# A change to a kernel

A Trainium2 kernel in raw Bass. Each change is traced through the code before it is run; then its result is given, and at the end why.

## The inputs

From the reference program:

~~~python
kernel_name = 'mk_gnn_preln_d1_gnn_r64_b75b6d'
_drawn_inputs = setup_inputs
def setup_inputs(seed: int=0):
    np.random.seed(seed)
    _w = jnp.asarray
    def _rec_inputs():
        import jax
        import jax.numpy as jnp
        _gk = jax.random.key(seed)
        x = -0.000202 + 1 * jax.random.normal(jax.random.fold_in(_gk, 1), (100000, 128), jnp.float32)
        src = jax.random.randint(jax.random.fold_in(_gk, 2), (50000,), 0, 100000, jnp.int32)
        dst = jax.random.randint(jax.random.fold_in(_gk, 3), (50000,), 0, 100000, jnp.int32)
        _o = jnp.argsort(dst, stable=True)
        src = src[_o]
        dst = dst[_o]
        edge_type_4 = jax.random.randint(jax.random.fold_in(_gk, 12), (50000,), 0, 4, jnp.int32)
        return (x, src, dst, edge_type_4)
    x, src, dst, edge_type_4 = _rec_inputs()
    def _L0_gnn_setup():
        import jax, jax.numpy as jnp
        import numpy as np
        N_NODES = 50000
        N_EDGES = 10000
        HIDDEN = 128
        EDGE_TYPES = 4
        key = jax.random.key(seed)
        ks = jax.random.split(key, 12)
        H, T = (HIDDEN, EDGE_TYPES)
        s1 = 1.0 / np.sqrt(2 * H)
        s2 = 1.0 / np.sqrt(H)
        return {'x': jax.random.normal(ks[0], (N_NODES, H), dtype=jnp.float32), 'edge_index': jax.random.randint(ks[1], (2, N_EDGES), 0, N_NODES, dtype=jnp.int64), 'edge_type': jax.random.randint(ks[2], (N_EDGES,), 0, T, dtype=jnp.int64), 'W1': jax.random.uniform(ks[3], (T, 2 * H, H), jnp.float32, -s1, s1), 'b1': jax.random.uniform(ks[4], (T, H), jnp.float32, -s1, s1), 'W2': jax.random.uniform(ks[5], (T, H, H), jnp.float32, -s2, s2), 'b2': jax.random.uniform(ks[6], (T, H), jnp.float32, -s2, s2), 'W_ih': jax.random.uniform(ks[7], (3 * H, H), jnp.float32, -s2, s2), 'W_hh': jax.random.uniform(ks[8], (3 * H, H), jnp.float32, -s2, s2), 'b_ih': jax.random.uniform(ks[9], (3 * H,), jnp.float32, -s2, s2), 'b_hh': jax.random.uniform(ks[10], (3 * H,), jnp.float32, -s2, s2)}
    _L0_gnn_all = _L0_gnn_setup()
    _L0_gnn_in = {k: v for k, v in _L0_gnn_all.items() if k in ('W1', 'b1', 'W2', 'b2', 'W_ih', 'W_hh', 'b_ih', 'b_hh')}
    del _L0_gnn_all
    return {'x': x, 'src': src, 'dst': dst, 'edge_type_4': edge_type_4, 'L0_gnn_W1': _L0_gnn_in['W1'], 'L0_gnn_b1': _L0_gnn_in['b1'], 'L0_gnn_W2': _L0_gnn_in['W2'], 'L0_gnn_b2': _L0_gnn_in['b2'], 'L0_gnn_W_ih': _L0_gnn_in['W_ih'], 'L0_gnn_W_hh': _L0_gnn_in['W_hh'], 'L0_gnn_b_ih': _L0_gnn_in['b_ih'], 'L0_gnn_b_hh': _L0_gnn_in['b_hh']}
def setup_inputs(seed=0):
    import zlib
    import numpy as np
    out = dict(_drawn_inputs(seed))
    spreads = {}
    factors = {'L0_gnn_b1': 27.024, 'L0_gnn_b2': 6.062, 'L0_gnn_b_hh': 4.909, 'L0_gnn_b_ih': 2.683}
    for name, (base, spread) in spreads.items():
        noise = np.random.default_rng([zlib.crc32(name.encode()), seed]).standard_normal(out[name].shape)
        drawn = base * np.exp(spread * noise) if base else spread * noise
        out[name] = jnp.asarray(drawn.astype(out[name].dtype))
    for name, factor in factors.items():
        out[name] = (out[name] * factor).astype(out[name].dtype)
    return out
~~~

## The kernel

This version passes the check below. Parts that the changes do not touch are left out, as marked.

~~~python
from contextlib import ExitStack
import concourse.bass as bass
from concourse import mybir
F32 = mybir.dt.float32
F32R = mybir.dt.float32r
I32 = mybir.dt.int32
ALU = mybir.AluOpType
ACT = mybir.ActivationFunctionType
AX_X = mybir.AxisListType.X
P = 128
D = 128
TYPES = 4
TILES = 4
GROUP = TILES * P
HALF = GROUP // 2
WIN = 64
EPS = 1e-5
RSQRT_SEED = 0x5F3759DF
CAP_TILES = 102
CAP = CAP_TILES * P
UNITS = 2 * CAP_TILES
PITCH = 272
ROW = 2 * D + 1
TAG = 2 * D
UNROLL = 8
HEAD = 32
LAG = 20
AHEAD = 7
MARGIN = 10
LEAD = 9
LN_COLS = 32
LN_LINKS = 16
def groups_of(rows):
    return -(-rows // GROUP)
def due(value):
    return not isinstance(value, int) or value > 0
def within(g, count):
    return not isinstance(g, int) or 0 <= g < count
def uses(g, slot, ring, inc):
    return (g - slot) * (inc // ring) + inc
def pipeline(eng, last, loop_end, step):
    for i in range(0, HEAD):
        step(i, i % UNROLL)
    with eng.Fori(HEAD, loop_end - UNROLL + 1, UNROLL) as i:
        for j in range(UNROLL):
            step(i + j, j)
    for i in range(loop_end, last + 1):
        step(i, i % UNROLL)
def gnn_layer(nc, x, edge_rows, dst_cols, dst_flat, types, W1, b1, W2, b2, WihT, WhhT, b_ih, b_hh, out):
    NODES = x.shape[0]
    NG = groups_of(NODES)
    EG = edge_rows.shape[1]
    ECOLS = EG * TILES
    EROWS = ECOLS * P
    SCATTERS = ECOLS // 2
    BOUNDS = 2 * NG
    BP = BOUNDS // 4
    LAST = NG - 1 + LAG + 2
    LOOP_END = (SCATTERS - LEAD) // UNROLL * UNROLL
    CHECKED = (ECOLS - 1 - TILES - MARGIN) // TILES + 1
    JUNK = TYPES * CAP
    lists = nc.dram_tensor("lists", (JUNK + EROWS, 2), I32, kind="Internal").ap()
    DENSE = TYPES * CAP
    MROWS = DENSE + NG * GROUP
    messages = nc.dram_tensor("messages", (MROWS, PITCH), F32, kind="Internal").ap()
    node_sums = nc.dram_tensor("node_sums", (NG * GROUP + P, D), F32, kind="Internal").ap()
    starts_dram = nc.dram_tensor("starts", (P * 16,), I32, kind="Internal").ap()
    ctx = ExitStack()
    with ctx:
        def sb(name, shape, dt=F32):
            return ctx.enter_context(nc.sbuf_tensor(name, shape, dt))
        def sem(name):
            return ctx.enter_context(nc.semaphore(name))
# ... lines 74 to 106 left out
        before = sb("before", [P, TYPES, ECOLS + 1])
        stage = sb("stage", [P, UNROLL, 2, 3], I32)
        rows_now = sb("rows_now", [P, UNROLL, 2, 2], I32)
# ... lines 110 to 133 left out
        e_msg = sb("e_msg", [P, UNROLL, 2, 260], F32R)
# ... lines 135 to 148 left out
        n_x = sb("n_x", [P, UNROLL, GROUP])
# ... lines 150 to 164 left out
        n_out = sb("n_out", [P, 4, GROUP])
        def borrow(buffer, at, width):
            return buffer.rearrange("p r w -> p (r w)")[:, at:at + width]
# ... lines 168 to 208 left out
        bank = [ctx.enter_context(nc.psum_tensor(f"bank{b}", [P, GROUP], F32)) for b in range(8)]
# ... lines 210 to 266 left out
        l_scattered = [sem(f"l_scattered{s}") for s in range(UNROLL)]
        l_loaded = [sem(f"l_loaded{s}") for s in range(UNROLL)]
        e_gathered = [sem(f"e_gathered{s}") for s in range(UNROLL)]
        e_stored = [sem(f"e_stored{s}") for s in range(UNROLL)]
        ln_ops = sem("ln_ops")
        n_stats = sem("n_stats")
        e_tagged = sem("e_tagged")
# ... lines 274 to 280 left out
        e_low = sem("e_low")
        n_loaded = [sem(f"n_loaded{s}") for s in range(UNROLL)]
        n_windowed = [sem(f"n_windowed{s}") for s in range(4)]
        n_stored = [sem(f"n_stored{s}") for s in range(4)]
        n_normed = sem("n_normed")
        n_turned = sem("n_turned")
        n_xhed = sem("n_xhed")
        n_reled = sem("n_reled")
        n_seled = sem("n_seled")
        n_summed = sem("n_summed")
# ... lines 291 to 304 left out
        n_eed = sem("n_eed")
        n_back = sem("n_back")
        n_outed = sem("n_outed")
        N_WEIGHTS = 8
        N_SPLITS = 3
        NODE_TILES = NG * TILES
        LN_LAST = max(UNITS, NG - 1 + LAG - 8)
        LN_END = LN_LAST
        GENERAL_STEP = 14
        block = ctx.enter_context(nc.Block())
        TAIL = NODES - (NG - 1) * GROUP
        parts = [(k, min(P, TAIL - k * P)) for k in range(TILES) if TAIL > k * P]
        def list_rows(q, pair_):
            first = bass.ds((q - pair_) * (P // 2) + 2 * pair_ * CAP, P) if not isinstance(q, int) else \
                slice(q // 2 * P + 2 * pair_ * CAP, q // 2 * P + 2 * pair_ * CAP + P)
            second = bass.ds((q - pair_) * (P // 2) + (2 * pair_ + 1) * CAP, P) if not isinstance(q, int) else \
                slice(q // 2 * P + (2 * pair_ + 1) * CAP, q // 2 * P + (2 * pair_ + 1) * CAP + P)
            return first, second
        def scatters_before(i):
            return min(i + LEAD, LEAD - 2 + 2 * i)
        @block.sync
        def _(sp):
            for k in range(TILES):
                rows = min(P, ECOLS - k * P)
                sp.dma_start(type_rows[0:rows, k, :], types[0, k * P * P:(k * P + rows) * P]
                             .rearrange("(c p) -> c p", p=P)).then_inc(s_types, 16)
            sp.dma_start(dst_i[:], dst_cols).then_inc(s_dst, 16)
            sp.dma_start(edge_cols, edge_rows).then_inc(s_edges, 16)
            sp.wait_ge(s_zeroed, 1)
            sp.dma_start(lists[0:TYPES * CAP, :].rearrange("(p c) k -> p (c k)", p=P), zeros).then_inc(s_cleared, 16)
            sp.dma_start(w1[:], W1.rearrange("t (k p) o -> p t k o", p=P)).then_inc(s_weights, 16)
            sp.dma_start(w2[:], W2.rearrange("t p o -> p t o")).then_inc(s_weights, 16)
            sp.dma_start(wih[:], WihT).then_inc(s_weights, 16)
            sp.dma_start(whh[:], WhhT).then_inc(s_weights, 16)
            sp.dma_start(bih[:], b_ih).then_inc(s_weights, 16)
            sp.dma_start(bhh[:], b_hh).then_inc(s_weights, 16)
            sp.dma_start(b1_cols[:], b1.rearrange("t p -> p t"), allow_slow_non_contiguous=True).then_inc(s_weights, 16)
            sp.dma_start(b2_two[:], b2.rearrange("(a t) o -> a (t o)", a=1).to_broadcast([2, TYPES * D])
                         ).then_inc(s_weights, 16)
            sp.dma_start(last_i, dst_cols[P - 1:P, :].to_broadcast([P, ECOLS])).then_inc(s_last, 16)
            def load_rows(q, m):
                first, second = list_rows(q, m % 2)
                sp.dma_start(rows_now[:, m % UNROLL, 0, :], lists[first, :]).then_inc(l_loaded[m % UNROLL], 16)
                w = q - 2 - LAG + 2
                if within(w, NG) and due(w - 3):
                    sp.wait_ge(n_summed, w - 3)
                sp.dma_start(rows_now[:, m % UNROLL, 1, :], lists[second, :]).then_inc(l_loaded[m % UNROLL], 16)
            def wait_scatters(first, last):
                for u in range(first, last):
                    sp.wait_ge(l_scattered[u % UNROLL], uses(u, u % UNROLL, UNROLL, 32))
            wait_scatters(0, 4)
            load_rows(0, 0)
            load_rows(1, 1)
            for n in range(2):
                sp.dma_start(pairs[:, n, :], dst_flat[n:n + EROWS].rearrange("(p c) -> p c", p=P)
                             ).then_inc(s_pairs, 16)
            def load_x(g, s):
                if isinstance(g, int) and g == NG - 1:
                    for k, rows in parts:
                        sp.dma_start(n_x[0:rows, s, k * D:(k + 1) * D],
                                     x[g * GROUP + k * P:g * GROUP + k * P + rows, :]).then_inc(n_loaded[s], 16)
                else:
                    sp.dma_start(n_x[:, s, :].rearrange("p (k d) -> p k d", k=TILES),
                                 x[bass.ds(g * GROUP, GROUP), :].rearrange("(k p) d -> p k d", p=P)
                                 ).then_inc(n_loaded[s], 16)
            def starts_and_general(i):
                if i == 7:
                    sp.wait_ge(s_starts_i, 1)
                    sp.dma_start(starts_dram.rearrange("(p c) -> p c", p=P), starts_i[:]).then_inc(s_starts_out, 16)
                    sp.wait_ge(s_starts_out, 16)
                    for n in range(2):
                        sp.dma_start(starts_two[:, n, :], starts_dram[4 * n:4 * n + 16 * BP]
                                     .rearrange("(p c) -> p c", p=BP)).then_inc(s_starts_two, 16)
                    sp.dma_start(starts[:], starts_dram[0:4 * BOUNDS].rearrange("(a n) -> a n", a=1)
                                 ).then_inc(s_starts, 16)
                if i == GENERAL_STEP:
                    sp.wait_ge(s_general, 1)
                    with sp.If(sp.value_load(general[:], min_val=0, max_val=1) > 0):
                        sp.wait_ge(g_blank, 1)
                        with sp.Fori(0, NODE_TILES) as n:
                            sp.dma_start(node_sums[bass.ds(n * P, P), :], g_zero).then_inc(g_cleared, 16)
                        sp.dma_start(node_sums[NG * GROUP:NG * GROUP + P, :], g_zero).then_inc(g_cleared, 16)
                        sp.wait_ge(g_scattered, 16 * ECOLS)
                        sp.dma_start(g_row_in, node_sums[0:P, :]).then_inc(g_loaded, 16)
                        with sp.Fori(0, NODE_TILES) as n:
                            sp.wait_ge(g_split, n + 1)
                            sp.dma_start(messages[bass.ds(n * P + DENSE, P), 0:ROW],
                                         g_row_out[:, 0:ROW]).then_inc(g_stored, 16)
                            sp.wait_ge(g_stored, 16 * n + 16)
                            sp.dma_start(g_row_in, node_sums[bass.ds(n * P + P, P), :]).then_inc(g_loaded, 16)
                        sp.wait_ge(g_starts, 1)
                    sp.wait_ge(s_starts, 16)
            def step(i, m):
                g = i - LAG + 9
                if within(g, NG):
                    if due(g - 7):
                        sp.wait_ge(n_xhed, g - 7)
                    load_x(g, (m - LAG + 9) % UNROLL)
                q, s = i - 10, (m - 10) % UNROLL
                if within(q, UNITS):
                    sp.wait_ge(e_low, q + 1)
                    first, second = list_rows(q, m % 2)
                    sp.dma_start(messages[first, 0:ROW], e_msg[:, s, 0, 0:ROW].bitcast(F32)).then_inc(e_stored[s], 16)
                    if within(i + 2, UNITS) and due(i - 5):
                        sp.wait_ge(e_tagged, i - 5)
                    sp.dma_start(messages[second, 0:ROW], e_msg[:, s, 1, 0:ROW].bitcast(F32)).then_inc(e_stored[s], 16)
                elif within(i + 2, UNITS) and due(i - 5):
                    sp.wait_ge(e_tagged, i - 5)
                q = i + 2
                if within(q, UNITS):
                    if isinstance(i, int):
                        known = 4 if i == 0 else min(scatters_before(i - 1), SCATTERS)
                        wait_scatters(known, min(scatters_before(i), SCATTERS))
                    else:
                        u, s = i + LEAD - 1, (m + LEAD - 1) % UNROLL
                        sp.wait_ge(l_scattered[s], uses(u, s, UNROLL, 32))
                    load_rows(q, m + 2)
                if isinstance(i, int):
                    starts_and_general(i)
                g, s = i - LAG - 2, (m - LAG - 2) % 4
                if within(g, NG):
                    sp.wait_ge(n_outed, g + 1)
                    if isinstance(g, int) and g == NG - 1:
                        for k, rows in parts:
                            sp.dma_start(out[g * GROUP + k * P:g * GROUP + k * P + rows, :],
                                         n_out[0:rows, s, k * D:(k + 1) * D]).then_inc(n_stored[s], 16)
                    else:
                        sp.dma_start(out[bass.ds(g * GROUP, GROUP), :].rearrange("(k p) d -> p k d", p=P),
                                     n_out[:, s, :].rearrange("p (k d) -> p k d", k=TILES)
                                     ).then_inc(n_stored[s], 16)
                g, s = i - LAG + 2, (m - LAG + 2) % 4
                if within(g, NG):
                    firsts = nc.values_load_multi_w_load_instructions(
                        starts[0:1, bass.ds(8 * g, 8)], engines=[mybir.EngineType.SP],
                        min_val=0, max_val=MROWS - WIN)[1]
                    if isinstance(g, int):
                        for q in range(0 if g == 0 else min(g + AHEAD, UNITS), min(g + AHEAD + 1, UNITS)):
                            sp.wait_ge(e_stored[q % UNROLL], uses(q, q % UNROLL, UNROLL, 32))
                    else:
                        q, qs = g + AHEAD, (m - LAG + 2 + AHEAD) % UNROLL
                        sp.wait_ge(e_stored[qs], uses(q, qs, UNROLL, 32))
                    if isinstance(i, int) and not within(i + 2, UNITS):
                        sp.wait_ge(n_summed, g - 3)
                    for half in range(2):
                        for t in range(TYPES):
                            at = t % 2 * WIN
                            sp.dma_start(n_win[at:at + WIN, s, 2 * half + t // 2, 0:ROW].bitcast(F32),
                                         messages[bass.ds(firsts[4 * half + t], WIN), 0:ROW]
                                         ).then_inc(n_windowed[s], 16)
            pipeline(sp, LAST, LOOP_END, step)
            for s in range(4):
                last = (NG - 1 - s) // 4 * 4 + s
                extra = 16 * (len(parts) - 1) if last == NG - 1 else 0
                sp.wait_ge(n_stored[s], uses(last, s, 4, 16) + extra)
        @block.gpsimd
        def _(pool):
            G = nc.gpsimd
            G.iota(iota_i[:], pattern=[[1, HALF]], base=0, channel_multiplier=0)
            G.iota(part_i[:], pattern=[[0, 1]], base=0, channel_multiplier=1)
# ... lines 464 to 470 left out
            def stage_records(u, m):
                s = m % UNROLL
                if due(u - 7):
                    pool.wait_ge(l_scattered[s], uses(u - 8, s, UNROLL, 32))
                G.tensor_copy(stage[:, s, :, :], records[:, bass.ds(2 * u, 2), :]).then_inc(l_staged, 1)
            def scatter(u, m):
                s = m % UNROLL
                for k in range(2):
                    G.indirect_dma_start(lists, bass.IndirectOffsetOnAxis(ap=stage[:, s, k, 2:3], axis=0),
                                         stage[:, s, k, 0:2], None).then_inc(l_scattered[s], 16)
            def gather(q, m):
                s = m % UNROLL
                for end in range(2):
                    for t in range(2):
                        G.indirect_dma_start(e_x[:, s, 2 * end + t, :], None, x,
                                             bass.IndirectOffsetOnAxis(ap=rows_now[:, s, t, end:end + 1], axis=0)
                                             ).then_inc(e_gathered[s], 16)
            def transfers_may_start(turn):
                pool.wait_ge(l_gated, turn)
                G.tensor_tensor(gate_word[:, 0:1], g_power[0:1, 0:1], g_power[0:1, 0:1], ALU.add).then_inc(l_gated, 1)
            def general_sums():
                pool.wait_ge(s_general, 1)
                with pool.If(pool.value_load(general[:], min_val=0, max_val=1) > 0):
                    pool.wait_ge(g_cleared, 16 * (NODE_TILES + 1))
                    G.tensor_tensor(gate_word[:, 1:2], g_power[0:1, 0:1], g_power[0:1, 0:1], ALU.add).then_inc(g_gated, 1)
                    with pool.Fori(0, ECOLS) as c:
                        pool.wait_ge(g_indexed, c + 1)
                        pool.wait_ge(g_gated, 3 * c + 1)
                        G.tensor_tensor(gate_word[:, 1:2], g_power[0:1, 0:1], g_power[0:1, 0:1], ALU.add).then_inc(g_gated, 1)
                        for end in range(2):
# ... lines 501 to 503 left out
                        G.indirect_dma_start(g_sum, None, node_sums,
                                             bass.IndirectOffsetOnAxis(ap=g_idx[:, 2:3], axis=0)).then_inc(g_fetched, 16)
                        pool.wait_ge(g_vared, c + 1)
                        G.tensor_tensor(g_rstd[:], g_var[:], g_power[:], ALU.pow).then_inc(g_rooted, 1)
                        pool.wait_ge(g_summed, c + 1)
                        pool.wait_ge(g_gated, 3 * c + 2)
                        G.tensor_tensor(gate_word[:, 1:2], g_power[0:1, 0:1], g_power[0:1, 0:1], ALU.add).then_inc(g_gated, 1)
                        G.indirect_dma_start(node_sums, bass.IndirectOffsetOnAxis(ap=g_idx[:, 2:3], axis=0),
                                             g_sum, None).then_inc(g_scattered, 16)
                        pool.wait_ge(g_scattered, 16 * c + 16)
                        pool.wait_ge(g_gated, 3 * c + 3)
                        G.tensor_tensor(gate_word[:, 1:2], g_power[0:1, 0:1], g_power[0:1, 0:1], ALU.add).then_inc(g_gated, 1)
            pool.wait_ge(s_cleared, 16)
            pool.wait_ge(s_spots, 1)
            for u in range(scatters_before(0)):
                stage_records(u, u)
            for u in range(scatters_before(0)):
                pool.wait_ge(l_staged, u + 1)
                scatter(u, u)
            pool.wait_ge(s_iota, 1)
            G.tensor_tensor(gate_word[:, 0:1], g_power[0:1, 0:1], g_power[0:1, 0:1], ALU.add).then_inc(l_gated, 1)
            def step(i, m):
                units = []
                if not isinstance(i, int):
                    units = [(i + LEAD, m + LEAD)]
                else:
                    units = [(u, u) for u in range(scatters_before(i), min(scatters_before(i + 1), SCATTERS))]
                for u, k in units:
                    stage_records(u, k)
                if within(i, UNITS):
                    pool.wait_ge(l_loaded[m % UNROLL], uses(i, m % UNROLL, UNROLL, 32))
                    if due(i - 7):
                        pool.wait_ge(e_normed, i - 7)
                for u, k in units:
                    pool.wait_ge(l_staged, u + 1)
                transfers_may_start(i + 1)
                for u, k in units:
                    scatter(u, k)
                if within(i, UNITS):
                    gather(i, m)
                g, s = i - LAG + 1, (m - LAG + 1) % UNROLL
                if within(g, NG):
                    pool.wait_ge(n_normed, g + 1)
                    if due(g - 3):
                        pool.wait_ge(n_outed, g - 3)
                    G.tensor_tensor(n_xh[:, s % 4, :], n_h[:, s % 2, :], n_x[:, s, :], ALU.add).then_inc(n_xhed, 1)
                if isinstance(i, int) and i == 3:
                    pool.wait_ge(s_rank_i, 1)
                    for b in range(4):
                        for k, table in enumerate((dst_flat[0:EROWS], types[0, :])):
                            G.indirect_dma_start(found[:, k, b, :], None, table.rearrange("(c p) -> c p", p=P),
                                                 bass.IndirectOffsetOnAxis(ap=rank_i[:, b:b + 1], axis=0)
                                                 ).then_inc(s_found, 16)
                if isinstance(i, int) and i == GENERAL_STEP:
                    general_sums()
            pipeline(pool, LAST, LOOP_END, step)
        @block.vector
        def _(dve):
            V = nc.vector
            chain = [0]
            def link(ins):
                chain[0] += 1
                ins.then_inc(s_prep, 1)
                dve.wait_ge(s_prep, chain[0])
            def find_spots():
# ... lines 569 to 579 left out
                link(V.tensor_scalar(ident[:], iota[:, 0:P], part[:], None, ALU.is_equal))
                dve.wait_ge(s_types, 16 * TILES)
                for k in range(TILES):
                    rows = min(P, ECOLS - k * P)
# ... lines 584 to 639 left out
            def find_starts():
                dve.wait_ge(s_found, 16 * 8)
                link(V.tensor_copy(found_f, found))
                link(V.tensor_tensor(smaller, found_f[:, 0], bound[:].unsqueeze(2).to_broadcast([P, 4, P]), ALU.is_lt))
                for t in range(TYPES):
                    link(V.scalar_tensor_tensor(out=mine, in0=found_f[:, 1], scalar=float(t), in1=smaller,
                                                op0=ALU.is_equal, op1=ALU.mult))
                    link(V.tensor_reduce(count[:, :, t:t + 1].rearrange("p b a -> p (b a)"), mine, AX_X, ALU.add))
                    link(V.scalar_tensor_tensor(out=starts_f[:, :, t], in0=base_count[:, :, t], scalar=float(t * CAP),
                                                in1=count[:, :, t], op0=ALU.add, op1=ALU.add))
                V.tensor_copy(starts_i[:], starts_f[:].rearrange("p b t -> p (b t)")).then_inc(s_starts_i, 1)
            def check_inputs():
                dve.wait_ge(s_pairs, 32)
                link(V.tensor_tensor(descends, pairs[:, 0, :], pairs[:, 1, :], ALU.is_gt))
# ... lines 654 to 684 left out
                V.tensor_scalar(general[:], bank[BT[0]][0:1, 0:1], 0.5, None, ALU.is_gt).then_inc(s_general, 1)
            def general_sums():
                dve.wait_ge(s_general, 1)
                with dve.If(dve.value_load(general[:], min_val=0, max_val=1) > 0):
                    V.memset(g_zero, 0.0).then_inc(g_blank, 1)
                    with dve.Fori(0, ECOLS) as c:
# ... lines 691 to 693 left out
                        V.tensor_copy(g_dst[:], dst_f[:, bass.ds(c, 1)])
                        V.tensor_copy(g_idx[:, 2:3], dst_i[:, bass.ds(c, 1)]).then_inc(g_indexed, 1)
                        dve.wait_ge(g_xed, 32 * c + 32)
                        V.bn_stats(g_bn[:, 0, :], g_x[:, 0, :])
# ... lines 698 to 739 left out
                    with dve.Fori(0, NODE_TILES) as n:
                        dve.wait_ge(g_loaded, 16 * n + 16)
                        V.tensor_copy(g_row_out[:, 0:D].bitcast(F32R), g_row_in)
                        V.tensor_copy(g_row_out[:, TAG:ROW], g_tag[:]).then_inc(g_blank, 1)
                        dve.wait_ge(g_blank, 2 * n + 3)
                        V.tensor_scalar(g_tag[:], g_tag[:], float(P), None, ALU.add).then_inc(g_blank, 1)
# ... lines 746 to 753 left out
            def edge_stats(q, m):
                s, r = m % UNROLL, m % 4
                dve.wait_ge(e_gathered[s], uses(q, s, UNROLL, 64))
                for k in range(4):
                    last = V.bn_stats(bn[:, 8 * r + k, :], e_x[:, s, k, :])
                return last
            def node_stats(g, m, r):
                s = m % UNROLL
                tail = isinstance(g, int) and g == NG - 1
                dve.wait_ge(n_loaded[s], uses(g, s, UNROLL, 16) + (16 * (len(parts) - 1) if tail else 0))
                for k in range(TILES):
                    last = V.bn_stats(bn[:, 8 * r + 4 + k, :], n_x[:, s, k * D:(k + 1) * D])
                return last
            def ln_chain(i, m):
# ... lines 768 to 773 left out
                def mark(ins):
                    done[0] += 1
                    ins.then_inc(ln_ops, 1)
                def link(ins):
                    mark(ins)
                    dve.wait_ge(ln_ops, first * (LN_LINKS // 4) + done[0])
                def square(old):
                    link(V.tensor_tensor(root_t[:], old, old, ALU.mult))
                def newton(old, new):
                    link(V.scalar_tensor_tensor(out=root_u[:], in0=root_t[:], scalar=-0.5, in1=var[:],
                                                op0=ALU.mult, op1=ALU.mult))
                    link(V.scalar_tensor_tensor(out=new, in0=root_u[:], scalar=1.5, in1=old, op0=ALU.add, op1=ALU.mult))
                if third == 0:
                    dve.wait_ge(n_stats, min(i, LN_LAST) if isinstance(i, int) else i)
                    halves = bn[:].rearrange("p k (h c) -> p k h c", h=2)
                    mark(V.tensor_tensor(pair[:], halves[:, :, 0, 1:3], halves[:, :, 1, 1:3], ALU.add))
# ... lines 790 to 801 left out
                if third == 2:
                    newton(root2[:], root[:])
                    square(root[:])
                    if due(first - 4):
                        dve.wait_ge(e_normed, first - 4)
                    if due(first - LAG + 5):
                        dve.wait_ge(n_normed, first - LAG + 5)
                    newton(root[:], rstd[:, slot, :])
                    link(V.tensor_tensor(shift[:, slot, :], minus_mean[:], rstd[:, slot, :], ALU.mult))
            def step(i, m):
                g, s = i - LAG - 2, (m - LAG - 2) % 4
                if within(g, NG):
                    dve.wait_ge(n_back, g + 1)
                    dve.wait_ge(n_xhed, g + 1)
                    if due(g - 3):
                        dve.wait_ge(n_stored[s], uses(g - 4, s, 4, 16))
                    V.tensor_tensor(n_out[:, s, :], n_xh[:, s, :], bank[BA][:], ALU.subtract).then_inc(n_outed, 1)
                q, s = i - 10, (m - 10) % UNROLL
                if within(q, UNITS):
                    dve.wait_ge(e_high, q + 1)
                    V.tensor_tensor(e_msg[:, s, :, D:2 * D],
                                    bank[BE1][:, message_part].rearrange("p (t d) -> p t d", t=2),
                                    e_msg[:, s, :, 0:D].bitcast(F32), ALU.subtract).then_inc(e_low, 1)
                g, s = i - LAG + 1, (m - LAG + 1) % 4
                if within(g, NG):
                    dve.wait_ge(n_windowed[s], uses(g, s, 4, 128))
                    V.tensor_tensor(n_rel[:, s % 2, :].rearrange("p (h k) -> p h k", h=2),
                                    n_win[:, s, :, TAG].bitcast(F32).rearrange("p (h k) -> p h k", h=2),
# ... lines 830 to 832 left out
                    if due(g - 1):
                        dve.wait_ge(n_summed, g - 1)
                    for k in range(4):
                        ins = V.tensor_scalar(n_sel[:, s % 2, k, :], iota[:], n_rel[:, s % 2, k:k + 1], None, ALU.is_equal)
                    ins.then_inc(n_seled, 1)
                g, s = i - LAG, (m - LAG) % 2
                if within(g, NG):
                    dve.wait_ge(n_red, g + 1)
                    dve.wait_ge(n_gate_hn, g + 1)
                    if due(g - 1):
                        dve.wait_ge(n_ned, g - 1)
                    V.scalar_tensor_tensor(out=n_t[:, s, :], in0=bank[BHN][:], scalar=bhh[:, 2:3], in1=n_r[:, s, :],
                                           op0=ALU.add, op1=ALU.mult).then_inc(n_ted, 1)
                q, s = i - 4, (m - 4) % UNROLL
                if within(q, UNITS):
                    if due(q - 7):
                        dve.wait_ge(e_stored[s], uses(q - 8, s, UNROLL, 32))
                    V.tensor_copy(e_msg[:, s, :, TAG].bitcast(F32), rows_now[:, s, :, 1]).then_inc(e_tagged, 1)
                last = None
                if within(i - 1, UNITS):
                    last = edge_stats(i - 1, m - 1)
                g, s = i - LAG + 1, (m - LAG + 1) % UNROLL
                if within(g, NG):
                    dve.wait_ge(n_hhi, g + 1)
                    V.tensor_tensor(n_h_lo[:, s % 2, :], bank[BT[s % 2]][:], n_h_hi[:, s % 2, :].bitcast(F32),
                                    ALU.subtract).then_inc(n_hlo, 1)
                if within(i - LAG + 8, NG):
                    last = node_stats(i - LAG + 8, m - LAG + 8, (m - 1) % 4)
                if last is not None:
# ... lines 862 to 892 left out
        def _(act):
            A = nc.scalar
            act.wait_ge(s_weights, 16 * N_WEIGHTS)
            for full, high in ((whh, whh_hi), (wih, wih_hi), (b2_two, b2_hi)):
                A.activation(high[:], full[:], ACT.Copy).then_inc(s_split, 1)
            def wait_norm(i, m):
                third = (m - 7) % 4
                act.wait_ge(ln_ops, (i - 7 - third) * (LN_LINKS // 4) + LN_LINKS)
                return (m - 7) % UNROLL // 4, 8 * third
            def normalise_edges(i, m, tiles):
                q, s = i - 7, (m - 7) % UNROLL
                if not within(q, UNITS):
                    return
                slot, col = wait_norm(i, m)
                if 0 in tiles and due(q - 1):
                    act.wait_ge(e_turned, q - 1)
                for k in tiles:
                    last = A.activation(e_h[:, s % 2, k, :], e_x[:, s, k, :], ACT.Relu,
                                        scale=rstd[:, slot, col + k:col + k + 1], bias=shift[:, slot, col + k:col + k + 1])
                if 3 in tiles:
                    last.then_inc(e_normed, 1)
            def normalise_nodes(i, m, tiles):
                g, s = i - LAG + 2, (m - LAG + 2) % UNROLL
                if not within(g, NG):
                    return
                slot, col = wait_norm(i, m)
                if 0 in tiles and due(g - 1):
                    act.wait_ge(n_turned, g - 1)
                    act.wait_ge(n_xhed, g - 1)
                for k in tiles:
                    cols = slice(k * D, (k + 1) * D)
                    last = A.activation(n_h[:, s % 2, cols], n_x[:, s, cols], ACT.Relu,
                                        scale=rstd[:, slot, col + 4 + k:col + 5 + k],
                                        bias=shift[:, slot, col + 4 + k:col + 5 + k])
                if 3 in tiles:
                    last.then_inc(n_normed, 1)
            def step(i, m):
                normalise_edges(i, m, (0, 1, 2))
                g, s = i - LAG, (m - LAG) % 2
                if within(g, NG):
                    act.wait_ge(n_gate_r, g + 1)
                    if due(g - 1):
                        act.wait_ge(n_ted, g - 1)
                    A.activation(n_r[:, s, :], bank[BRZ][:], ACT.Sigmoid, bias=bsum[:, 0:1]).then_inc(n_red, 1)
                normalise_edges(i, m, (3,))
                q, s = i - 8, (m - 8) % 2
                if within(q, UNITS):
                    act.wait_ge(e_turned, q + 1)
                    if due(q - 1):
                        act.wait_ge(e_hid, q - 1)
                    A.activation(e_ht[:, s, :], bank[BE0][:], ACT.Copy).then_inc(e_evaced, 1)
                g, s = i - LAG + 1, (m - LAG + 1) % 2
                if within(g, NG):
                    act.wait_ge(n_turned, g + 1)
                    if due(g - 1):
                        act.wait_ge(n_gate_z, g - 1)
                    A.activation(n_h_hi[:, s, :], bank[BT[s]][:], ACT.Copy).then_inc(n_hhi, 1)
                    act.wait_ge(n_summed, g + 1)
                    A.activation(n_a_hi[:, s, :], bank[BA][:], ACT.Copy).then_inc(n_ahi, 1)
                normalise_nodes(i, m, (0,))
                q, s = i - 9, (m - 9) % 2
                if within(q, UNITS):
                    act.wait_ge(e_hid, q + 1)
                    if due(q - 1):
                        act.wait_ge(e_messaged, q - 1)
                    for t in range(2):
                        cols = slice(t * P, (t + 1) * P)
                        kind = 2 * ((m - 9) % 2) + t
                        last = A.activation(e_r[:, s, cols], bank[BE1][:, cols], ACT.Relu, bias=b1_cols[:, kind:kind + 1])
                    last.then_inc(e_relued, 1)
                normalise_nodes(i, m, (1, 2))
                g, s = i - LAG, (m - LAG) % 2
                if within(g, NG):
                    act.wait_ge(n_ued, g + 1)
                    if due(g - 1):
                        act.wait_ge(n_ded, g - 1)
                    A.activation(n_n[:, s, :], n_t[:, s, :], ACT.Tanh, bias=bih[:, 2:3]).then_inc(n_ned, 1)
                    act.wait_ge(n_gate_z, g + 1)
                    if due(g - 1):
                        act.wait_ge(n_eed, g - 1)
                    A.activation(n_zc[:, s, :], bank[BRZ][:], ACT.Sigmoid, bias=bneg[:, 1:2],
                                 scale=-1.0).then_inc(n_zed, 1)
                normalise_nodes(i, m, (3,))
                q, s = i - 9, (m - 9) % UNROLL
                if within(q, UNITS):
                    act.wait_ge(e_messaged, q + 1)
                    act.wait_ge(e_tagged, q + 1)
                    A.activation(e_msg[:, s, :, 0:D], bank[BE1][:, message_part].rearrange("p (t d) -> p t d", t=2),
                                 ACT.Copy).then_inc(e_high, 1)
            pipeline(act, LAST, LOOP_END, step)
        @block.tensor
        def _(pe):
            T = nc.tensor
# ... lines 986 to 996 left out
            def product(o, w_hi, w_lo, v_hi, v_lo, start, stop):
                T.matmul(o, w_hi, v_hi, start=start, stop=False)
                T.matmul(o, w_hi, v_lo, start=False, stop=False)
                return T.matmul(o, w_lo, v_hi, start=False, stop=stop)
            def gate(b, row, s, sources):
                cols = slice(row * D, (row + 1) * D)
                for n, source in enumerate(sources):
                    w_hi, w_lo, v_hi, v_lo = {"h": (whh_hi, whh_lo, n_h_hi, n_h_lo),
                                              "a": (wih_hi, wih_lo, n_a_hi, n_a_lo)}[source]
                    last = product(bank[b][:], w_hi[:, cols], w_lo[:, cols], v_hi[:, s, :], v_lo[:, s, :],
                                   n == 0, n == len(sources) - 1)
                return last
            def general_sums():
                pe.wait_ge(s_general, 1)
                with pe.If(pe.value_load(general[:], min_val=0, max_val=1) > 0):
# ... lines 1012 to 1033 left out
            def step(i, m):
# ... lines 1035 to 1053 left out
                if within(g, NG):
# ... lines 1055 to 1061 left out
                    if due(g - 2):
                        pe.wait_ge(n_outed, g - 2)
                    elif due(g):
                        pe.wait_ge(n_alo, g)
                    w = (m - LAG + 1) % 4
                    for half in range(2):
                        o = bank[BA][:, half * HALF:(half + 1) * HALF]
                        for n in range(4):
                            k, part_ = 2 * half + n // 2, n % 2
                            last = T.matmul(o, n_win[:, w, k, part_ * D:(part_ + 1) * D], n_sel[:, s, k, :],
                                            start=n == 0, stop=n == 3)
                    last.then_inc(n_summed, 1)
                q, s = i - 9, (m - 9) % 2
                if within(q, UNITS):
                    pe.wait_ge(e_evaced, q + 1)
                    if due(q):
                        pe.wait_ge(e_low, q)
                    for t in range(2):
                        o = bank[BE1][:, t * P:(t + 1) * P]
# ... lines 1081 to 1118 left out
def kernel(**inputs):
# ... lines 1120 to 1146 left out
    args = [nc.dram_tensor(f"in_{name}", a.shape, mybir.dt.from_np(a.dtype), kind="ExternalInput").ap()
            for name, a in arrays.items()]
    out = nc.dram_tensor("out_0", arrays["x"].shape, F32, kind="ExternalOutput").ap()
# ... lines 1150 to 1153 left out
~~~

## The check

Each version is built for the chip and then run in the instruction-level simulator with its race detector on. The run must end, and the outputs must be finite and agree with the reference within bounds. A version can fail by a data race, a semaphore race, a deadlock, NaN or inf, wrong values, a read of memory that it has not written, or a refusal by the build. The simulator fills memory that was never written with NaN and refuses most reads of bytes that still belong to an earlier tile. The race detector takes semaphore waits and drains, with what follows from them, as order. Queue order serves between TensorE's matmuls and transposes, except in the row-tile case below; on another engine it does not order a compute instruction's write after an earlier compute instruction's read, whatever the distance. It also counts as data races, when nothing orders them, two engines on one PSUM bank and 32-partition quadrant, reads included; two matmuls from different row tiles of one tiling mode into one bank and quadrant; and two Pool instructions in which different Q7 cores both read or both write the same 16 partitions, the cores being counted from each operand's start partition. A wait on an engine's compute instruction covers its earlier compute instructions. Most reads of SBUF or PSUM bytes last written under another tensor's name are refused, padding included.

## Change 1, to the kernel above

~~~diff
--- before.py
+++ after.py
@@ -314,12 +314,9 @@
         block = ctx.enter_context(nc.Block())
         TAIL = NODES - (NG - 1) * GROUP
         parts = [(k, min(P, TAIL - k * P)) for k in range(TILES) if TAIL > k * P]
-        def list_rows(q, pair_):
-            first = bass.ds((q - pair_) * (P // 2) + 2 * pair_ * CAP, P) if not isinstance(q, int) else \
-                slice(q // 2 * P + 2 * pair_ * CAP, q // 2 * P + 2 * pair_ * CAP + P)
-            second = bass.ds((q - pair_) * (P // 2) + (2 * pair_ + 1) * CAP, P) if not isinstance(q, int) else \
-                slice(q // 2 * P + (2 * pair_ + 1) * CAP, q // 2 * P + (2 * pair_ + 1) * CAP + P)
-            return first, second
+        def unit_rows(table, q, pair_):
+            two = table[2 * pair_ * CAP:2 * (pair_ + 1) * CAP, :].rearrange("(t c) w -> c t w", t=2)
+            return two[bass.ds((q - pair_) * (P // 2), P), :, :]
         def scatters_before(i):
             return min(i + LEAD, LEAD - 2 + 2 * i)
         @block.sync
@@ -343,12 +340,8 @@
                          ).then_inc(s_weights, 16)
             sp.dma_start(last_i, dst_cols[P - 1:P, :].to_broadcast([P, ECOLS])).then_inc(s_last, 16)
             def load_rows(q, m):
-                first, second = list_rows(q, m % 2)
-                sp.dma_start(rows_now[:, m % UNROLL, 0, :], lists[first, :]).then_inc(l_loaded[m % UNROLL], 16)
-                w = q - 2 - LAG + 2
-                if within(w, NG) and due(w - 3):
-                    sp.wait_ge(n_summed, w - 3)
-                sp.dma_start(rows_now[:, m % UNROLL, 1, :], lists[second, :]).then_inc(l_loaded[m % UNROLL], 16)
+                s = m % UNROLL
+                sp.dma_start(rows_now[:, s], unit_rows(lists, q, m % 2)).then_inc(l_loaded[s], 16)
             def wait_scatters(first, last):
                 for u in range(first, last):
                     sp.wait_ge(l_scattered[u % UNROLL], uses(u, u % UNROLL, UNROLL, 32))
@@ -358,15 +351,6 @@
             for n in range(2):
                 sp.dma_start(pairs[:, n, :], dst_flat[n:n + EROWS].rearrange("(p c) -> p c", p=P)
                              ).then_inc(s_pairs, 16)
-            def load_x(g, s):
-                if isinstance(g, int) and g == NG - 1:
-                    for k, rows in parts:
-                        sp.dma_start(n_x[0:rows, s, k * D:(k + 1) * D],
-                                     x[g * GROUP + k * P:g * GROUP + k * P + rows, :]).then_inc(n_loaded[s], 16)
-                else:
-                    sp.dma_start(n_x[:, s, :].rearrange("p (k d) -> p k d", k=TILES),
-                                 x[bass.ds(g * GROUP, GROUP), :].rearrange("(k p) d -> p k d", p=P)
-                                 ).then_inc(n_loaded[s], 16)
             def starts_and_general(i):
                 if i == 7:
                     sp.wait_ge(s_starts_i, 1)
@@ -395,59 +379,38 @@
                         sp.wait_ge(g_starts, 1)
                     sp.wait_ge(s_starts, 16)
             def step(i, m):
-                g = i - LAG + 9
-                if within(g, NG):
-                    if due(g - 7):
-                        sp.wait_ge(n_xhed, g - 7)
-                    load_x(g, (m - LAG + 9) % UNROLL)
-                q, s = i - 10, (m - 10) % UNROLL
-                if within(q, UNITS):
-                    sp.wait_ge(e_low, q + 1)
-                    first, second = list_rows(q, m % 2)
-                    sp.dma_start(messages[first, 0:ROW], e_msg[:, s, 0, 0:ROW].bitcast(F32)).then_inc(e_stored[s], 16)
-                    if within(i + 2, UNITS) and due(i - 5):
-                        sp.wait_ge(e_tagged, i - 5)
-                    sp.dma_start(messages[second, 0:ROW], e_msg[:, s, 1, 0:ROW].bitcast(F32)).then_inc(e_stored[s], 16)
-                elif within(i + 2, UNITS) and due(i - 5):
-                    sp.wait_ge(e_tagged, i - 5)
-                q = i + 2
+                q, s = i + 2, (m + 2) % UNROLL
                 if within(q, UNITS):
                     if isinstance(i, int):
                         known = 4 if i == 0 else min(scatters_before(i - 1), SCATTERS)
                         wait_scatters(known, min(scatters_before(i), SCATTERS))
+                        if due(q - 7):
+                            sp.wait_ge(e_tagged, q - 7)
                     else:
-                        u, s = i + LEAD - 1, (m + LEAD - 1) % UNROLL
-                        sp.wait_ge(l_scattered[s], uses(u, s, UNROLL, 32))
+                        u, us = i + LEAD - 1, (m + LEAD - 1) % UNROLL
+                        sp.wait_ge(l_scattered[us], uses(u, us, UNROLL, 32))
                     load_rows(q, m + 2)
                 if isinstance(i, int):
                     starts_and_general(i)
-                g, s = i - LAG - 2, (m - LAG - 2) % 4
-                if within(g, NG):
-                    sp.wait_ge(n_outed, g + 1)
-                    if isinstance(g, int) and g == NG - 1:
-                        for k, rows in parts:
-                            sp.dma_start(out[g * GROUP + k * P:g * GROUP + k * P + rows, :],
-                                         n_out[0:rows, s, k * D:(k + 1) * D]).then_inc(n_stored[s], 16)
-                    else:
-                        sp.dma_start(out[bass.ds(g * GROUP, GROUP), :].rearrange("(k p) d -> p k d", p=P),
-                                     n_out[:, s, :].rearrange("p (k d) -> p k d", k=TILES)
-                                     ).then_inc(n_stored[s], 16)
                 g, s = i - LAG + 2, (m - LAG + 2) % 4
                 if within(g, NG):
                     firsts = nc.values_load_multi_w_load_instructions(
                         starts[0:1, bass.ds(8 * g, 8)], engines=[mybir.EngineType.SP],
-                        min_val=0, max_val=MROWS - WIN)[1]
+                        min_val=0, max_val=MROWS - WIN, skip_runtime_bounds_check_because=
+                        "check_inputs flags any start past its list's last window, and general_sums replaces them all")[1]
                     if isinstance(g, int):
                         for q in range(0 if g == 0 else min(g + AHEAD, UNITS), min(g + AHEAD + 1, UNITS)):
-                            sp.wait_ge(e_stored[q % UNROLL], uses(q, q % UNROLL, UNROLL, 32))
+                            sp.wait_ge(e_stored[q % UNROLL], uses(q, q % UNROLL, UNROLL, 16))
                     else:
                         q, qs = g + AHEAD, (m - LAG + 2 + AHEAD) % UNROLL
-                        sp.wait_ge(e_stored[qs], uses(q, qs, UNROLL, 32))
-                    if isinstance(i, int) and not within(i + 2, UNITS):
+                        sp.wait_ge(e_stored[qs], uses(q, qs, UNROLL, 16))
+                    if isinstance(g, int) and due(g - 3):
                         sp.wait_ge(n_summed, g - 3)
                     for half in range(2):
                         for t in range(TYPES):
                             at = t % 2 * WIN
+                            if half == 0 and t == 1 and within(g + LAG - 6, UNITS):
+                                sp.wait_ge(e_tagged, g + LAG - 6)
                             sp.dma_start(n_win[at:at + WIN, s, 2 * half + t // 2, 0:ROW].bitcast(F32),
                                          messages[bass.ds(firsts[4 * half + t], WIN), 0:ROW]
                                          ).then_inc(n_windowed[s], 16)
@@ -531,7 +494,7 @@
                 for u, k in units:
                     stage_records(u, k)
                 if within(i, UNITS):
-                    pool.wait_ge(l_loaded[m % UNROLL], uses(i, m % UNROLL, UNROLL, 32))
+                    pool.wait_ge(l_loaded[m % UNROLL], uses(i, m % UNROLL, UNROLL, 16))
                     if due(i - 7):
                         pool.wait_ge(e_normed, i - 7)
                 for u, k in units:
@@ -846,7 +809,7 @@
                 q, s = i - 4, (m - 4) % UNROLL
                 if within(q, UNITS):
                     if due(q - 7):
-                        dve.wait_ge(e_stored[s], uses(q - 8, s, UNROLL, 32))
+                        dve.wait_ge(e_stored[s], uses(q - 8, s, UNROLL, 16))
                     V.tensor_copy(e_msg[:, s, :, TAG].bitcast(F32), rows_now[:, s, :, 1]).then_inc(e_tagged, 1)
                 last = None
                 if within(i - 1, UNITS):
@@ -926,6 +889,38 @@
                                         bias=shift[:, slot, col + 4 + k:col + 5 + k])
                 if 3 in tiles:
                     last.then_inc(n_normed, 1)
+            def load_x(i, m):
+                g, s = i - LAG + 9, (m - LAG + 9) % UNROLL
+                if not within(g, NG):
+                    return
+                if due(g - 7):
+                    act.wait_ge(n_xhed, g - 7)
+                if isinstance(g, int) and g == NG - 1:
+                    for k, rows in parts:
+                        act.dma_start(n_x[0:rows, s, k * D:(k + 1) * D],
+                                      x[g * GROUP + k * P:g * GROUP + k * P + rows, :]).then_inc(n_loaded[s], 16)
+                else:
+                    act.dma_start(n_x[:, s, :].rearrange("p (k d) -> p k d", k=TILES),
+                                  x[bass.ds(g * GROUP, GROUP), :].rearrange("(k p) d -> p k d", p=P)
+                                  ).then_inc(n_loaded[s], 16)
+            def store_messages(i, m):
+                q, s = i - 10, (m - 10) % UNROLL
+                if within(q, UNITS):
+                    act.wait_ge(e_low, q + 1)
+                    act.dma_start(unit_rows(messages, q, m % 2)[:, :, 0:ROW], e_msg[:, s, :, 0:ROW].bitcast(F32)
+                                  ).then_inc(e_stored[s], 16)
+            def store_out(i, m):
+                g, s = i - LAG - 2, (m - LAG - 2) % 4
+                if not within(g, NG):
+                    return
+                act.wait_ge(n_outed, g + 1)
+                if isinstance(g, int) and g == NG - 1:
+                    for k, rows in parts:
+                        act.dma_start(out[g * GROUP + k * P:g * GROUP + k * P + rows, :],
+                                      n_out[0:rows, s, k * D:(k + 1) * D]).then_inc(n_stored[s], 16)
+                else:
+                    act.dma_start(out[bass.ds(g * GROUP, GROUP), :].rearrange("(k p) d -> p k d", p=P),
+                                  n_out[:, s, :].rearrange("p (k d) -> p k d", k=TILES)).then_inc(n_stored[s], 16)
             def step(i, m):
                 normalise_edges(i, m, (0, 1, 2))
                 g, s = i - LAG, (m - LAG) % 2
@@ -935,6 +930,7 @@
                         act.wait_ge(n_ted, g - 1)
                     A.activation(n_r[:, s, :], bank[BRZ][:], ACT.Sigmoid, bias=bsum[:, 0:1]).then_inc(n_red, 1)
                 normalise_edges(i, m, (3,))
+                store_messages(i, m)
                 q, s = i - 8, (m - 8) % 2
                 if within(q, UNITS):
                     act.wait_ge(e_turned, q + 1)
@@ -950,6 +946,8 @@
                     act.wait_ge(n_summed, g + 1)
                     A.activation(n_a_hi[:, s, :], bank[BA][:], ACT.Copy).then_inc(n_ahi, 1)
                 normalise_nodes(i, m, (0,))
+                store_out(i, m)
+                load_x(i, m)
                 q, s = i - 9, (m - 9) % 2
                 if within(q, UNITS):
                     act.wait_ge(e_hid, q + 1)
~~~

### Trace

1. The hunks, in order.
- `list_rows` is replaced by `unit_rows`, which views two lists of `lists` or `messages` as `c t w` and takes P rows.
- `load_rows` becomes one DMA into `rows_now[:, s]`, adding 16 to `l_loaded[s]`. Its inner `n_summed` wait goes.
- SP loses `load_x`, the message store and the output store. It also loses the `e_tagged` waits beside the store.
- SP gains a static `e_tagged` wait, one inside the window loads, and `n_summed` only where `g` is an int. `values_load...` gets a skip reason.
- `e_stored` and `l_loaded` waits on SP, Pool and DVE go from 32 to 16 per use.
- ACT gains `load_x`, `store_messages` and `store_out`, touching `n_x`, `e_msg`, `n_out`, `n_loaded`, `e_stored` and `n_stored`.

2. Sizes. NODES 100000 gives NG = 196. The names indicate 50000 edges padded to 98 groups, so ECOLS = 392, SCATTERS = 196, UNITS = 204, LAST = 217 and LOOP_END = 184. Static steps are 0..31 and 184..217; the loop covers 32..183.

3. Does `unit_rows` address the same rows? CAP = 13056. For q = 23, pair 1, the slice is rows 26112..52223, viewed as [13056, 2, w], and `ds(22 * 64, 128)` takes c = 1408..1535 for t = 0 and 1. The old form gave 11*128 + 2*CAP and 11*128 + 3*CAP: the same rows. `m % 2` is q's parity, since 2, 10 and HEAD are even. The largest q is 203: 202*64 + 128 = 13056, exactly CAP. The DRAM side is [128, 2, 2] against `rows_now[:, s]` [128, 2, 2], or [128, 2, 257] against `e_msg[:, s, :, 0:ROW]`. The SBUF partition stays in dim 0 and no dtype is cast, so HWDGE may carry it.

4. Do the counts agree? `uses(q, s, 8, 16)` is (q - s)*2 + 16: 16 for q = 3, 32 for q = 11. One DMA adds 16. All four readers of the two semaphores (Pool `l_loaded`, DVE `e_stored`, both SP branches) changed, and no printed reader keeps 32.

5. Can two DMAs on one semaphore slot overlap? Store q follows `e_low` q+1, after DVE's tag of q, which waited `e_stored` for q-8. Load q follows `e_tagged` q-7, behind the tag of q-8, whose `edge_stats` waited for its gathers, which waited `l_loaded`. No use of a slot starts before the prior full count was seen.

6. `rows_now` reuse in the loop. The load at step i overwrites unit i-6's slot, so it needs `e_tagged >= i - 5`. The loop branch has no such wait before `load_rows`. The preceding step i-1 executed `sp.wait_ge(e_tagged, g + LAG - 6)`, with g = i-19: i-19+14 = i-5. At i = 32, static step 31 has g = 13 and waits 27 = 32-5. Back edges keep that order, and static tail steps have their own `q - 7` = i-5. The gathers' index reads are covered, because DVE awaited `e_gathered` three steps before that tag.

7. `n_win` reuse in the loop looks exposed: with a symbolic g, no `n_summed` wait precedes the window DMAs. At step i, g = i-18, and slot g % 4 was last read by group g-4, requiring `n_summed >= i - 21`. SP waits `e_stored` for q = g+7 = i-11. ACT issues that store in its step i-1. In step i-2 ACT executed `act.wait_ge(n_summed, g + 1)` with its g = i-21, that is `n_summed >= i - 20`. The store was therefore issued after a stronger wait, and its completion carries the order to SP. At i = 100 the need is 79 and ACT saw 80. DVE's tag read of `n_win` precedes `n_seled` and the matmuls. In the tail the explicit `g - 3` wait applies.

8. `store_messages`, data. The high part comes from ACT before `e_high`, the low part from DVE at `e_low`, and the tag from DVE earlier. `act.wait_ge(e_low, q + 1)` covers all three, since a wait on a compute instruction covers that engine's earlier compute instructions and DVE awaited `e_high`. The next tag in that slot waits for the store.

9. Can that wait close a cycle? At ACT step i it needs `e_low` i-9, made early in DVE step i. DVE first needs `n_back` and `n_xhed` for group i-22, then `e_high` i-9, from ACT step i-1. `n_xhed` i-21 is old. `n_back` comes from PE, whose step is partly left out. The printed PE waits ask only for `e_evaced` i-8, from ACT step i-1, and `e_low` i-9. `n_red` of step i is signalled before the store. No printed line makes DVE's early part wait on the later part of ACT step i; the unseen PE lines leave a small doubt.

10. `store_out` waits `n_outed` i-21. ACT has just waited `n_summed` i-18. The window slot `w` indicates the matmul group is i-19, so PE itself waited `n_outed` g-2 = i-21 first, and the new wait is already met for those steps. At 215..217 group i-22 is stored with no later summed group; DVE's part stands at the start of its step. The `n_stored` totals match DVE's slot waits and SP's final ones, the last group's part counts included.

11. `load_x` waits `n_xhed` g-7 with g = i-11, so i-18: Pool's group i-19 in its step i. That needs `n_normed` i-18 (ACT step i-1), `e_normed` i-7 (ACT step i-1), `n_outed` i-22 (DVE step i-1) and `l_loaded` i (SP step i-2). None comes from later in ACT step i. DVE's `node_stats` at step i uses group i-12, loaded at ACT step i-1. ACT's earlier readers of the slot are behind `n_normed`, which precedes `n_xhed`.

12. First writes of `n_x`. `borrow` may place setup scratch there; the users are left out. Group 0 loads at step 11 in either version. The old load at step i followed SP's `e_low` i-10 from step i-1; the new one follows `e_low` i-9 in the same step, later on DVE. What it loses is SP's `s_general` wait from step 14 on, which matters only if checking scratch sits in the upper slots and is read late. This cannot be decided from the printed lines.

13. Window reads still wait for each unit once: q = 0..7 at g = 0, then g+7, up to 202 at g = 195. Unit 203's store has no SP wait in either version and holds the ends of two lists, beyond the roughly 12500 rows a type expects. The skip reason alters only a runtime bounds check; starts past the limit go to the general path, per its text.

14. Weighed up: every printed reuse closes. The riskiest is the `n_win` overwrite in the loop, closed by ACT's `n_summed` wait one step before the store whose `e_stored` SP awaits. The remaining doubts are a cycle through hidden PE lines and borrowed `n_x` scratch. The forecast is a pass.

Verdict before the run: it passes the check (chance of passing: 79 in 100).

### Result

The version passed the check. It also gave the right result on a Trainium2 chip.

## Why change 1 passed

A near version failed with a data race:

~~~text
RaceCondition: Single-core race (core 0)
WRITE(rows_now) without proper synchronization with prior op READ(rows_now) which is DVE instruction #621, but this WRITE is only synchronized with DVE instructions through #614. The current op is SDMA packets on HWDGE queue of SP (qSPDynamicHW) engines 0,1,2,3,4,5,6,7,8,9,10,11,12,13,14,15 (#168 on engine 0).
Prior Instruction I-6598 : DVE TensorCopy wait:S[e_stored2]>=48 out=[dt.float32@e_msg_set+1296:[[4160, 128], [260, 2]]] in=[dt.int32@rows_now_set+9:[[32, 128], [2, 2]]]  update:S[e_tagged]++1
[cut]
~~~

From that version to this one:

~~~diff
--- before.py
+++ after.py
@@ -410,5 +410,5 @@
                         for t in range(TYPES):
                             at = t % 2 * WIN
-                            if not isinstance(g, int) and half == 0 and t == 1:
+                            if half == 0 and t == 1 and within(g + LAG - 6, UNITS):
                                 sp.wait_ge(e_tagged, g + LAG - 6)
                             sp.dma_start(n_win[at:at + WIN, s, 2 * half + t // 2, 0:ROW].bitcast(F32),
~~~

The weakest spot is `rows_now` at the seam between the head and the `Fori`. Unit q's load reuses the slot of q-8, so it needs `e_tagged` at q-7. Static steps wait for that directly; the loop branch does not, and relies on the window-load wait of the preceding step.

At i = 32 the load is unit 34, slot 2, overwriting unit 26, and needs 27. Static step 31 (g = 13) loaded unit 33 behind a wait for 26. Its window loads now execute `sp.wait_ge(e_tagged, g + LAG - 6)`, which is 27.

The near version had the guard `not isinstance(g, int)`, which skips that wait at step 31, leaving 26. Its message fits: the unordered read waits `S[e_stored2]>=48`, and `uses(18, 2, 8, 16)` is 48, so it is the tag copy of unit 26. Its offset 9 is slot 2's second word, and the write is on SP's queue. The step is thus pinned by arithmetic.

The rule comes from the check's text and the message: SP's write must be ordered after DVE's read through a wait. `e_stored[4]` at 48, the newest store awaited by step 31's window loads (unit 20), cannot cover unit 26's tag. At the far seam, step 183 waits 179, and static step 184 waits 179 itself.

The trace in hindsight. Step 6 decided it: "At i = 32, static step 31 has g = 13 and waits 27 = 32-5" is the seam where the near version broke, and its numbers recount correctly.

One false statement, in step 9: "The printed PE waits ask only for e_evaced i-8, from ACT step i-1, and e_low i-9". The printed PE code also waits `n_outed` g-2 or `n_alo` g, and `s_general`; step 10 itself uses the `n_outed` wait. The conclusion there survives.

Step 9 (the PE step), step 10 (the group inferred from `w`) and step 12 (users of borrowed `n_x`) rested on left-out lines. The run settles the first two and the scratch doubt for this version in the simulator; the chip run separately gave the right result.

To carry over. When a pipelined kernel mixes unrolled static steps with a runtime loop and a buffer-reuse wait is moved to the preceding step, check the first loop trip: unless other waits already order the loop's first write, the last static step must execute that wait with the value that write needs.
